# A change to a kernel

A Trainium2 kernel in raw Bass. Each change is traced through the code before it is run; then its result is given, and at the end why.

## The inputs

From the reference program:

~~~python
kernel_name = 'mk_adj_ffn_d1_adj_r2_e482e7'
~~~

The reference program's inputs, by name, type and shape:

~~~text
x: float32 [16, 512, 128]
adj: float32 [512, 512]
L0_gnn_W1: float32 [128, 128]
L0_gnn_b1: float32 [128]
L0_gnn_W2: float32 [128, 128]
L0_gnn_b2: float32 [128]
L0_ffn_W1: float32 [128, 512]
L0_ffn_b1: float32 [512]
L0_ffn_Wg: float32 [512, 8]
L0_ffn_bg: float32 [8]
L0_ffn_Wd: float32 [8, 512, 128]
L0_ffn_bd: float32 [8, 128]
~~~

## The kernel

This version passes the check below. Parts that the changes do not touch are left out, as marked.

~~~python
from contextlib import ExitStack
import concourse.bass as bass
import concourse.mybir as mybir
F32 = mybir.dt.float32
I32 = mybir.dt.int32
ALU = mybir.AluOpType
ACT = mybir.ActivationFunctionType
AX = mybir.AxisListType.X
P = 128
N = 512
NC = N // P
class Order:
    def __init__(self, engine, sem):
        self.engine, self.sem, self.n = engine, sem, 0
    def then(self, instruction):
        instruction.then_inc(self.sem, 1)
        self.n += 1
        self.engine.wait_ge(self.sem, self.n)
    def lag(self, instruction):
        instruction.then_inc(self.sem, 1)
        self.n += 1
        if self.n > 1:
            self.engine.wait_ge(self.sem, self.n - 1)
    def plain(self, instruction):
        instruction.then_inc(self.sem, 1)
        self.n += 1
        return self.n
    def upto(self, number):
        self.engine.wait_ge(self.sem, number)
    def settle(self):
        self.engine.wait_ge(self.sem, self.n)
    def restart(self):
        self.engine.sem_clear(self.sem)
        self.n = 0
class Mem:
    def __init__(self, nc, ctx, prefix=""):
        self.nc, self.ctx, self.prefix = nc, ctx, prefix
    def sb(self, name, shape, dtype=F32):
        return self.ctx.enter_context(self.nc.sbuf_tensor(self.prefix + name, shape, dtype))
    def ps(self, name, shape, dtype=F32):
        return self.ctx.enter_context(self.nc.psum_tensor(self.prefix + name, shape, dtype))
    def sem(self, name):
        return self.ctx.enter_context(self.nc.semaphore(self.prefix + name))
def constants(nc, G):
    with ExitStack() as ctx:
        M = Mem(nc, ctx)
# ... lines 47 to 50 left out
        conv = M.sem("converted")
        block = ctx.enter_context(nc.Block())
        @block.gpsimd
        def _(pool):
            nc.gpsimd.iota(ramp[:], [[1, N]], base=0, channel_multiplier=0).then_inc(iota_done, 1)
            nc.gpsimd.iota(rowi[:], [[P, NC]], base=0, channel_multiplier=1).then_inc(iota_done, 1)
            pool.wait_ge(ident_zero, 1)
            nc.gpsimd.affine_select(out=G.ident[:], in_=G.ident[:], compare_op=ALU.not_equal, fill=1.0,
                                    base=0, pattern=[[-1, P]], channel_multiplier=1).then_inc(ident_done, 1)
            pool.wait_ge(ident_done, 1)
        @block.vector
        def _(dve):
            nc.vector.memset(G.ident[:], 0.0).then_inc(ident_zero, 1)
            nc.vector.memset(G.ones[:], 1.0).then_inc(ones_done, 1)
            nc.vector.memset(G.V[:], 0.0).then_inc(ones_done, 1)
            dve.wait_ge(ones_done, 2)
            dve.wait_ge(iota_done, 2)
            nc.vector.tensor_copy(G.colnum[:], ramp[:]).then_inc(conv, 1)
            nc.vector.tensor_copy(G.rownum[:], rowi[:]).then_inc(conv, 1)
# ... lines 70 to 77 stand in the diff
        A = G.A
        dg = M.sb("dg", [P, NC, P])
        s = M.sb("small", [P, 10, NC])
        cs = M.ps("cs", [P, NC])
        rb = M.ps("rb", [P, N])
        tr = M.ps("tr", [P, NC, N])
        loaded, dchain = M.sem("adj_loaded"), M.sem("dve_order")
# ... lines 85 to 87 left out
        block = ctx.enter_context(nc.Block())
        rs, dd, deg, pos, inv, y, t, y2, dr = (s[:, i, :] for i in range(9))
        @block.sync
        def _(sp):
            sp.dma_start(A[:], adj.rearrange("(c p) n -> p c n", p=P)).then_inc(loaded, 16)
        @block.tensor
        def _(pe):
# ... lines 95 to 109 left out
        def _(act):
            act.wait_ge(dsq, 1)
            nc.scalar.activation(y, inv, ACT.Sqrt).then_inc(rooted, 1)
        @block.vector
        def _(dve):
# ... lines 115 to 139 left out
            dve.sem_inc(diag_ready, 1)
            dve.wait_ge(bcast, 1)
            for c in range(NC):
# ... lines 143 to 145 left out
                o.then(nc.vector.scalar_tensor_tensor(dcc, G.ident[:], dr[:, c:c + 1], dcc, ALU.mult, ALU.add))
            dve.sem_inc(scaled, 1)
            dve.wait_ge(transposed, 1)
            for c in range(NC):
# ... lines 150 to 399 stand in the diff
class Leaf:
    def __init__(self, M):
        f = lambda n, *shape: M.sb("leaf_" + n, [1, *shape])
        self.d, self.e2, self.am, self.nb = f("d", LEAF), f("e2", LEAF), f("am", LEAF), f("nb", LEAF)
# ... lines 404 to 406 left out
        self.w, self.pick, self.pw = f("w", 3, LEAF), f("pick", 3, LEAF), f("pw", LEAF)
        self.s, self.half, self.minus = f("s", 16), f("half", 2), f("minus", 2)
        self.tm, self.track, self.sign = f("tm", 2), f("track", 64, 2), f("sign", 2)
# ... lines 410 to 418 stand in the diff
    order.then(g.memset(Lf.bb[:], TINY))
    order.then(g.memset(Lf.w[:], 0.0))
    order.then(g.memset(Lf.pick[:], 0.0))
    order.then(g.memset(Lf.track[:], 1.0))
    order.then(g.memset(Lf.track[:, :, 1], 0.0))
# ... lines 424 to 430 stand in the diff
    d, e2, w, pick, pw, s = Lf.d, Lf.e2, Lf.w, Lf.pick, Lf.pw, Lf.s
    tt, ts = nc.gpsimd.tensor_tensor, nc.gpsimd.tensor_scalar
    then = order.then
    flag, dlt, h, rt, ab, wi, sg, f1 = (s[:, i:i + 1] for i in range(8))
    half, mone = Lf.half[:, 0:1], Lf.minus[:, 0:1]
# ... lines 436 to 464 left out
    first, mu = Lf.tm[:, 0:1], Lf.tm[:, 1:2]
# ... lines 466 to 470 left out
    am, nb, bb, q, qi, gam, p = Lf.am, Lf.nb, Lf.bb, Lf.q, Lf.qi, Lf.gam, Lf.p
# ... lines 472 to 490 left out
def leaf_finish(nc, G, order):
    Lf = G.leaf
    tt, ts = nc.gpsimd.tensor_tensor, nc.gpsimd.tensor_scalar
    then = order.then
    a, b = Lf.track[:, :, 0], Lf.track[:, :, 1]
    then(ts(b, b, -1.0, Lf.d[:, 0:1], ALU.mult, ALU.add))
    then(tt(a, a, b, ALU.mult))
    then(ts(a, a, 0.0, 2.0, ALU.is_ge, ALU.mult))
    then(ts(a, a, -1.0, None, ALU.add))
    for width in (32, 16, 8, 4, 2, 1):
        then(tt(Lf.track[:, 0:width, 0], Lf.track[:, 0:width, 0], Lf.track[:, width:2 * width, 0], ALU.mult))
    then(ts(Lf.sign[:, 0:1], Lf.s[:, 0:1], -2.0, 1.0, ALU.mult, ALU.add))
    then(tt(Lf.sign[:, 0:1], Lf.sign[:, 0:1], Lf.track[:, 0:1, 0], ALU.mult))
HALF = P // 2
MID = N // 2
POINTS = 15
GROUPS = N // HALF
LANES = GROUPS * POINTS
GRID = HALF * LANES
PASSES = 3
TURN = 32
# ... lines 512 to 514 left out
SUM_ROWS = 4
PAIR_ROWS = 2 * SUM_ROWS
STEPS = 8
def eigenvalues(nc, G):
    with ExitStack() as ctx:
        M = Mem(nc, ctx, "ev_")
        v = nc.vector
        BF = mybir.dt.bfloat16
# ... lines 523 to 525 left out
        sgn = M.sb("sgn", [P, 2, TURN + 1, LANES], BF)
# ... lines 527 to 530 left out
        lo = M.sb("lo", [P, GROUPS])
# ... lines 532 to 536 left out
        sc = M.sb("sc", [P, LANES])
# ... lines 538 to 542 left out
        part = M.sb("part", [P, LANES // 2])
# ... lines 544 to 553 left out
        order_s = M.sem("order")
# ... lines 555 to 562 left out
        block = ctx.enter_context(nc.Block())
        top, bottom = slice(0, HALF), slice(HALF, P)
        flat = lambda a: a.rearrange("p g j -> p (g j)")
# ... lines 566 to 746 left out
        M = Mem(nc, ctx, "vec_")
# ... lines 748 to 761 left out
        part = M.sb("part", [P, N])
# ... lines 763 to 769 left out
        order_s, chain_s = M.sem("order"), M.sem("chain")
        pick_s, max_s, total_s, root_s = M.sem("pick_s"), M.sem("max_s"), M.sem("total_s"), M.sem("root_s")
        block = ctx.enter_context(nc.Block())
# ... lines 773 to 775 left out
        def _(pe):
            pe.wait_ge(pick_s, 1)
            nc.tensor.matmul(lmax[:], G.ones[:], pick[:], start=True, stop=True).then_inc(max_s, 1)
        @block.scalar
        def _(act):
            act.wait_ge(total_s, 1)
            nc.scalar.activation(inv, total, ACT.Sqrt).then_inc(root_s, 1)
# ... lines 783 to 932 left out
        M = Mem(nc, ctx, "bt_")
        v, V, Y = nc.vector, G.V, G.U
# ... lines 935 to 946 left out
        order_s, root_in, rooted = M.sem("order"), M.sem("root_in"), M.sem("rooted")
        y_ready, scaled_s = M.sem("y_ready"), M.sem("scaled")
        pe_s, dve_s = M.sem("pe_done"), M.sem("dve_done")
        block = ctx.enter_context(nc.Block())
        levels = 6
        @block.scalar
        def _(act):
            act.wait_ge(root_in, 1)
            nc.scalar.activation(rt[:], G.tau_b[:], ACT.Sqrt).then_inc(rooted, 1)
# ... lines 956 to 1057 left out
D = 128
# ... lines 1059 to 1061 left out
    mean, var, root, rec, tmp = (st[:, i, 0:rows] for i in range(5))
    wide = lambda a: a.unsqueeze(2).broadcast_to([P, rows, D])
# ... lines 1064 to 1085 left out
def graph_layer(nc, G):
    with ExitStack() as ctx:
        M = Mem(nc, ctx, "gnn_")
# ... lines 1089 to 1096 left out
        py = M.ps("py", [P, 2, N])
        order_s, root_in, rooted = M.sem("order"), M.sem("root_in"), M.sem("rooted")
        f_s, agg_s, a_s, h_s, hr_s, o_s, of_s = (M.sem(n) for n in
            ("f_ready", "agg_ready", "agg_copied", "h_ready", "h_copied", "o_ready", "o_copied"))
        y_s, yf_s = M.sem("y_ready"), M.sem("y_added")
        block = ctx.enter_context(nc.Block())
        GB = N // D
# ... lines 1104 to 1129 left out
        def _(act):
            with act.Fori(0, B) as t:
                act.wait_ge(root_in, t + 1)
                nc.scalar.activation(st[:, 2, :], st[:, 1, :], ACT.Sqrt).then_inc(rooted, 1)
                act.wait_ge(agg_s, t + 1)
                nc.scalar.copy(aT[:], pagg[:]).then_inc(a_s, 1)
                act.wait_ge(h_s, t + 1)
                nc.scalar.activation(hT[:], ph[:], ACT.Relu, bias=G.gb1[:]).then_inc(hr_s, 1)
        @block.vector
        def _(dve):
            dve.wait_ge(G.x_loaded, 16 * NC)
            dve.wait_ge(G.w_loaded, 16 * G.n_loads)
            with dve.Fori(0, B) as t:
                o = Order(dve, order_s)
                o.restart()
                xb = X[:, :, bass.ds(t, 1), :].rearrange("p c b d -> p c (b d)")
# ... lines 1146 to 1153 left out
            for c in range(NC):
                for q in range(B // GB):
                    dve.wait_ge(y_s, i + 1)
                    xs = X[:, c, q * GB:(q + 1) * GB, :].rearrange("p b d -> p (b d)")
# ... lines 1158 to 1161 left out
E = 8
def expert_layer(nc, G, out):
    with ExitStack() as ctx:
        M = Mem(nc, ctx, "ffn_")
# ... lines 1166 to 1174 left out
        sel = M.sb("sel", [P, NC, E])
# ... lines 1176 to 1179 left out
        pT, pH, pB = M.ps("pT", [P, N]), M.ps("pH", [P, 2, N]), M.ps("pB", [P, NC, D])
        pL = pT[:, 0:NC * E].rearrange("p (c e) -> p c e", c=NC)
# ... lines 1182 to 1188 stand in the diff
        @block.tensor
        def _(pe):
            with pe.Fori(0, B) as t:
# ... lines 1192 to 1196 left out
                for j in range(JH):
                    if j > 1:
                        pe.wait_ge(S["h_copied"], t * JH + j - 1)
                    nc.tensor.matmul(pH[:, j % 2, :], G.fW1[:, j * P:(j + 1) * P], xT[:], start=True,
                                     stop=True).then_inc(S["h_ready"], 1)
# ... lines 1202 to 1225 left out
        def _(act):
            with act.Fori(0, B) as t:
                act.wait_ge(root_in, t + 1)
                nc.scalar.activation(st[:, 2, :], st[:, 1, :], ACT.Sqrt).then_inc(rooted, 1)
                act.wait_ge(S["xT_ready"], t + 1)
                nc.scalar.copy(xT[:], pT[:]).then_inc(S["xT_copied"], 1)
                for j in range(JH):
                    act.wait_ge(S["h_ready"], t * JH + j + 1)
                    nc.scalar.activation(hT[:, j, :], pH[:, j % 2, :], ACT.Gelu, bias=G.fb1[:, j:j + 1]).then_inc(S["h_copied"], 1)
                act.wait_ge(S["exp_in"], t + 1)
                nc.scalar.activation(ex[:], lg[:], ACT.Exp).then_inc(S["exp_done"], 1)
                act.wait_ge(S["wT_ready"], t + 1)
# ... lines 1238 to 1244 stand in the diff
                xb = X[:, :, bass.ds(t, 1), :].rearrange("p c b d -> p c (b d)")
                return normalise_stages(nc, o, lambda: dve.wait_ge(rooted, t + 1), lambda: dve.sem_inc(root_in, 1),
                                        xb, f[:], sq[:], st, NC)
            def batch(t, stages):
                top, den, pm, m2 = (mx[:, i, :] for i in range(4))
# ... lines 1250 to 1253 left out
                dve.sem_inc(S["exp_in"], 1)
# ... lines 1255 to 1263 left out
                dve.sem_inc(S["w_ready"], 1)
                xc = lambda c: X[:, c, bass.ds(t, 1), :].rearrange("p b d -> p (b d)")
                for c in range(NC):
# ... lines 1267 to 1271 left out
                    dve.sem_inc(S["y_taken"], 1)
                    if c < len(stages):
                        stages[c]()
                        if c == len(stages) - 1:
                            dve.sem_inc(S["f_ready"], 1)
                dve.wait_ge(S["bias_ready"], t + 1)
                for c in range(NC):
                    o.then(v.tensor_tensor(xc(c), acc[:, c, :], pB[:, c, :], ALU.add))
                dve.sem_inc(S["finished"], 1)
            dve.sem_inc(S["y_taken"], 2)
            for stage in layernorm(0, o):
                stage()
            dve.sem_inc(S["f_ready"], 1)
            with dve.Fori(0, B - 1) as t:
# ... lines 1286 to 1293 stand in the diff
            with sp.Fori(0, B) as t:
                sp.wait_ge(S["finished"], t + 1)
                sp.dma_start(out_v[:, bass.ds(t, 1), :, :].rearrange("p b c d -> p (b c) d"),
                             X[:, :, bass.ds(t, 1), :].rearrange("p c b d -> p c (b d)")).then_inc(S["stored"], 16)
            sp.wait_ge(S["stored"], 16 * B)
def load_everything(nc, G, x, gW1, gb1, gW2, gb2, fW1, fb1, fWg, fbg, fWd, fbd):
    block_ctx = ExitStack()
    with block_ctx as ctx:
        block = ctx.enter_context(nc.Block())
        @block.sync
        def _(sp):
# ... lines 1305 to 1323 left out
def build(nc, x, adj, gW1, gb1, gW2, gb2, fW1, fb1, fWg, fbg, fWd, fbd, out):
    with ExitStack() as ctx:
        M = Mem(nc, ctx)
        G = Globals()
        G.ident = M.sb("ident", [P, P])
        G.ones = M.sb("ones", [P, P])
        G.colnum = M.sb("colnum", [P, N])
        G.rownum = M.sb("rownum", [P, NC])
        G.rowprev = M.sb("rowprev", [P, NC])
        G.rowprev2 = M.sb("rowprev2", [P, NC])
        G.V = M.sb("V", [P, NC, N])
        G.d_b = M.sb("d_b", [P, N])
        G.e_b = M.sb("e_b", [P, N])
# ... lines 1337 to 1345 stand in the diff
        G.fb1, G.fWg, G.fbg, G.fbd = M.sb("fb1", [P, NC]), M.sb("fWg", [P, NC, E]), M.sb("fbg", [P, E]), M.sb("fbd", [E, D])
# ... lines 1347 to 1354 stand in the diff
        load_everything(nc, G, x, gW1, gb1, gW2, gb2, fW1, fb1, fWg, fbg, fWd, fbd)
        back_transform(nc, G)
# ... lines 1357 to 1360 left out
def kernel(**inputs):
# ... lines 1362 to 1367 left out
    for name in _INS:
        a = _np.ascontiguousarray(inputs[name])
        arrays[f"in_{name}"] = a
        args.append(nc.dram_tensor(f"in_{name}", a.shape, _mybir.dt.from_np(a.dtype), kind="ExternalInput").ap())
# ... lines 1372 to 1375 left out
~~~

## The check

Each version is built for the chip and then run in the instruction-level simulator with its race detector on. The run must end, and the outputs must be finite and agree with the reference within bounds. A version can fail by a data race, a semaphore race, a deadlock, NaN or inf, wrong values, a read of memory that it has not written, or a refusal by the build. The simulator fills memory that was never written with NaN and refuses most reads of bytes that still belong to an earlier tile.

## Change 1, to the kernel above

~~~diff
--- before.py
+++ after.py
@@ -70,8 +70,7 @@
             dve.wait_ge(conv, 2)
             nc.vector.tensor_scalar(G.rowprev[:], G.rownum[:], -1.0, None, ALU.add).then_inc(conv, 1)
             nc.vector.tensor_scalar(G.rowprev2[:], G.rownum[:], -2.0, None, ALU.add).then_inc(conv, 1)
-            nc.vector.memset(G.Apad[:, :, N:], 0.0).then_inc(conv, 1)
-            dve.wait_ge(conv, 5)
+            dve.wait_ge(conv, 4)
 def normalised_laplacian(nc, G, adj):
     with ExitStack() as ctx:
         M = Mem(nc, ctx)
@@ -150,250 +149,346 @@
                 o.then(nc.vector.tensor_tensor(A[:, c, :], A[:, c, :], tr[:, c, :], ALU.add))
                 o.then(nc.vector.tensor_scalar(A[:, c, :], A[:, c, :], 0.5, None, ALU.mult))
 NB_PANEL = 8
-FILL_NORM, FILL_COLUMN = 2560, 3072
-def householder(nc, G, b):
-    W = NC - b
-    j0, NB = b * P, N - b * P
-    nb, panels = NB_PANEL, P // NB_PANEL
-    mid = j0 + (W // 2) * P
-    parts = [(j0, mid), (mid, N)] if W > 1 else [(j0, N)]
-    np_ = len(parts)
-    A, ident, ones, rownum, rowprev = G.A, G.ident, G.ones, G.rownum, G.rowprev
+COLUMNS = N - 1
+NUDGE = 1e-11
+FILL_DOTS, FILL_NEXT, FILL_PANEL = 1024, 1024, 1024
+def shape_of(k):
+    return (k + 1) // P, NC - (k + 1) // P, (k + 1) % P
+def parts_of(w0):
+    W = NC - w0
+    mid = (w0 + W // 2) * P
+    return [(w0 * P, mid), (mid, N)] if W > 1 else [(w0 * P, N)]
+def tridiagonalise(nc, G):
+    nb = NB_PANEL
+    A, ident, ones = G.A, G.ident, G.ones
     with ExitStack() as ctx:
-        M = Mem(nc, ctx, f"h{b}_")
-        panel = M.sb("panel", [P, W, 3, nb])
-        panelT = M.sb("panelT", [2 * nb, 2, NB])
-        vpad = M.sb("vpad", [P, W, 32])
-        before = M.sb("before", [P, 1])
-        xs = M.sb("xs", [P, 3, W])
-        signed = M.sb("signed", [P, W])
-        toh = M.sb("toh", [P, W])
-        g = M.sb("g", [P, W])
-        vm = M.sb("vm", [P, W])
-        tp = M.sb("tp", [P, 2, W])
-        onehot = M.sb("onehot", [P, 2, W])
-        below = M.sb("below", [P, 2, W])
-        mv1 = M.sb("mv1", [P, 2, W + 1])
-        mv2 = M.sb("mv2", [P, 3, 2, W])
-        T = M.sb("T", [P, 2, W, 2 * nb])
-        C = M.sb("C", [P, 2, W, 2 * nb])
-        cd = M.sb("cd", [P, 2, 2 * nb])
-        cor = M.sb("cor", [P, 2, W])
+        M = Mem(nc, ctx, "h_")
+        VW = M.sb("VW", [P, NC, 2, 2 * nb])
+        panelT = M.sb("panelT", [2 * nb, 2, N])
+        vp = M.sb("vp", [P, NC, 32])
+        junk = M.sb("junk", [P, 2, NC])
+        mvn = M.sb("mvn", [P, 2])
+        mvd = M.sb("mvd", [P, 3])
+        below = M.sb("below", [P, P, NC])
+        pivot = M.sb("pivot", [P, P, NC])
+        xtm = M.sb("xtm", [P, NC])
+        rym = M.sb("rym", [P, NC])
+        y = M.sb("y", [P, NC])
+        a_col = M.sb("a_col", [P, NC])
+        m1 = M.sb("m1", [P, NC])
+        m2 = M.sb("m2", [P, NC])
+        C = M.sb("C", [P, 2, NC, 2 * nb])
+        cor = M.sb("cor", [P, 2, NC])
         rows = M.sb("rows", [P, N])
-        sel = M.sb("sel", [P, 1])
+        zr = M.sb("zr", [P, 2 * nb])
+        sel = M.sb("sel", [P, NC])
+        guard = M.sb("guard", [P, 1])
         zeros = M.sb("zeros", [P, N], mybir.dt.bfloat16)
-        sa = M.sb("sa", [P, 2])
-        pd = M.sb("pd", [P, 3])
         sc = M.sb("sc", [P, 12])
-        upd = M.ps("upd", [P, W, N])
-        trp = M.ps("trp", [P, 2, N])
+        sg, root, rcp, tw, den, r, op, c0, c1, c2, z1, hh = (sc[:, i:i + 1] for i in range(12))
+        z2 = M.sb("z2", [P, 1])
+        trailing = M.ps("trailing", [P, NC - 1, N])
         prow = M.ps("prow", [P, 2, N])
-        psd, ps2 = trp[:, 0, 0:4 * W * nb], trp[:, 0, 4 * W * nb:4 * W * nb + 6 * W]
-        pcol, ps1 = trp[:, 1, 0:W], trp[:, 1, W:W + 2 * (W + 1)]
-        names = ("dve_order", "setup", "mv1_ready", "sums_ready", "norm_in", "norm_ready", "v_ready", "products_ready",
-                 "rows_ready", "rows_copied", "panel_sums_ready", "pcol_ready", "mv2_ready", "dots_ready",
-                 "panel_full", "transposed", "transposes_copied", "updates_ready", "A_updated",
-                 "stored")
-        names += (("leaf_order",) if LEAF_SWEEPS[b] else ())
+        dve_bank, norm_bank, z_bank = M.ps("dve_bank", [P, N]), M.ps("norm_bank", [P, N]), M.ps("z_bank", [P, N])
+        pcol, pd = dve_bank[:, 0:NC], dve_bank[:, NC:NC + 2]
+        nrm = norm_bank[:, 0:2]
+        zz, pdw = z_bank[:, 0:4 * nb].rearrange("p (a j) -> p a j", a=2), z_bank[:, 4 * nb:4 * nb + 3]
+        upd = lambda i: trailing[:, i - 1, :] if i else prow[:, 1, :]
+        spare = trailing[:, NC - 2, :]
+        names = ("dve_order", "act_order", "setup", "first_entry", "first_sum", "first_stored", "x_ready", "norm_in",
+                 "norm_ready", "root_ready", "scalars_ready", "v_ready", "rows_ready", "rows_copied", "zrow_ready",
+                 "zrow_copied", "z_ready", "pcol_ready", "dots_in", "dots_ready", "w_dots_ready", "dots_taken", "h_ready", "w_ready",
+                 "transposed", "transposes_copied", "updates_ready", "A_updated", "leaf_order")
         S = {n: M.sem(n) for n in names}
-        root, rcp, twice, sgn, sig, den, tau, htau, v1, k1, h = (sc[:, i:i + 1] for i in range(11))
         block = ctx.enter_context(nc.Block())
+        panels = [k for k in range(COLUMNS) if k % nb == nb - 1 and k + 1 < COLUMNS]
+        ended = lambda k: k // nb
+        parts_before = [0]
+        for k in range(COLUMNS):
+            parts_before.append(parts_before[-1] + (2 if shape_of(k)[1] > 2 else 0))
+        z_before = [0]
+        zrow_before = [0]
+        for k in range(COLUMNS):
+            z_before.append(z_before[-1] + (1 if k % nb else 0))
+            zrow_before.append(zrow_before[-1] + (1 if k % nb and shape_of(k)[1] > 2 else 0))
+        adds_before = {}
+        adds = 0
+        for k in panels:
+            adds_before[k] = adds
+            adds += len(parts_of(shape_of(k + 1)[0]))
         def keep_clock(columns):
             while columns > 0:
                 n = min(columns, N)
-                nc.tensor.matmul(upd[:, 0, 0:n], zeros[:, 0:P], zeros[:, 0:n], start=True, stop=True)
+                nc.tensor.matmul(spare[:, 0:n], zeros[:, 0:P], zeros[:, 0:n], start=True, stop=True)
                 columns -= n
         @block.tensor
         def _(pe):
+            mm = nc.tensor.matmul
+            def end_of_panel(k):
+                w1 = shape_of(k + 1)[0]
+                pe.wait_ge(S["w_ready"], k + 1)
+                for half in range(2):
+                    for i in range(w1, NC):
+                        last = nc.tensor.transpose(prow[0:2 * nb, half, i * P:(i + 1) * P],
+                                                   VW[:, i, half, :], ident[:])
+                    last.then_inc(S["transposed"], 1)
+                keep_clock(FILL_PANEL)
+                pe.wait_ge(S["transposes_copied"], 2 * (ended(k) + 1))
+                for i in range(w1, NC):
+                    last = mm(upd(i)[:, w1 * P:N], panelT[:, 0, i * P:(i + 1) * P], panelT[:, 1, w1 * P:N],
+                              start=True, stop=True)
+                    last.then_inc(S["updates_ready"], 1)
+            pe.wait_ge(S["first_entry"], 1)
+            mm(pdw[:, 0:1], ones[:], mvd[:, 0:1], start=True, stop=True).then_inc(S["first_sum"], 1)
             pe.wait_ge(S["setup"], 1)
-            with pe.Fori(0, panels) as q:
-                for t in range(nb):
-                    s = q * nb + t
-                    pe.wait_ge(S["mv1_ready"], s + 1)
-                    nc.tensor.matmul(ps1, ones[:], mv1[:].rearrange("p a c -> p (a c)"),
-                                     start=True, stop=True).then_inc(S["sums_ready"], 1)
-                    keep_clock(FILL_NORM)
-                    pe.wait_ge(S["v_ready"], s + 1)
+            for k in range(COLUMNS):
+                w0, W, p = shape_of(k)
+                n = 2 * (k % nb)
+                parts = parts_of(w0)
+                VWn, WVn = VW[:, :, 0, 0:n], VW[:, :, 1, 0:n]
+                def norm():
+                    pe.wait_ge(S["norm_in"], k + 1)
+                    mm(nrm, ones[:], mvn[:], start=True, stop=True).then_inc(S["norm_ready"], 1)
+                def pivot_row():
+                    return mm(zz[:, 1, 0:n], ident[:, p:p + 1].broadcast_to([P, P]), WVn[:, w0, :],
+                              start=True, stop=True)
+                def updated(part):
+                    if n == 0 and k:
+                        pe.wait_ge(S["A_updated"], adds_before[k - 1] + part + 1)
+                pe.wait_ge(S["x_ready"], k + 1)
+                if n == 0:
+                    norm()
+                    if k:
+                        end_of_panel(k - 1)
+                if W > 2:
                     for part, (lo, hi) in enumerate(parts):
+                        updated(part)
                         for i in range(W):
-                            last = nc.tensor.matmul(prow[32 * i:32 * i + 32, part, lo:hi], vpad[:, i, :],
-                                                    A[:, b + i, lo:hi], start=True, stop=True)
+                            last = mm(prow[32 * i:32 * i + 32, part, lo:hi], vp[:, w0 + i, :], A[:, w0 + i, lo:hi],
+                                      start=True, stop=True)
                         last.then_inc(S["rows_ready"], 1)
-                        if part == 0:
-                            pe.wait_ge(S["products_ready"], s + 1)
-                            nc.tensor.matmul(psd, ones[:], T[:].rearrange("p g w j -> p (g w j)"),
-                                             start=True, stop=True).then_inc(S["panel_sums_ready"], 1)
+                        if n and part == 0:
+                            norm()
+                    if n:
+                        pe.wait_ge(S["rows_copied"], parts_before[k] + 1)
+                        pe.wait_ge(S["w_ready"], k)
+                        for i in range(W):
+                            last = mm(prow[32 * i:32 * i + 32, 0, 0:n], vp[:, w0 + i, :], WVn[:, w0 + i, :],
+                                      start=True, stop=True)
+                        last.then_inc(S["zrow_ready"], 1)
+                        pe.wait_ge(S["dots_taken"], k)
+                        pivot_row()
                     for part, (lo, hi) in enumerate(parts):
-                        pe.wait_ge(S["rows_copied"], np_ * s + part + 1)
+                        pe.wait_ge(S["rows_copied"], parts_before[k] + part + 1)
+                        if n and part:
+                            pe.wait_ge(S["zrow_copied"], zrow_before[k] + 1)
+                            mm(zz[:, 0, 0:n], sel[:, W - 1:W].broadcast_to([P, P]), zr[:, 0:n],
+                               start=True, stop=True).then_inc(S["z_ready"], 1)
                         for c in range(lo // P, hi // P):
-                            last = nc.tensor.matmul(pcol[:, c - b:c - b + 1], rows[:, c * P:(c + 1) * P], sel[:],
-                                                    start=True, stop=True)
+                            last = mm(pcol[:, c:c + 1], rows[:, c * P:(c + 1) * P], sel[:, W - 1:W],
+                                      start=True, stop=True)
                     last.then_inc(S["pcol_ready"], 1)
-                    pe.wait_ge(S["mv2_ready"], s + 1)
-                    nc.tensor.matmul(ps2, ones[:], mv2[:].rearrange("p a g c -> p (a g c)"),
-                                     start=True, stop=True).then_inc(S["dots_ready"], 1)
-                    keep_clock(FILL_COLUMN)
-                pe.wait_ge(S["panel_full"], q + 1)
-                for half in range(2):
-                    for i in range(W):
-                        last = nc.tensor.transpose(trp[0:2 * nb, half, i * P:(i + 1) * P],
-                                                   panel[:, i, half:half + 2, :].rearrange("p a j -> p (a j)"),
-                                                   ident[:])
-                    last.then_inc(S["transposed"], 1)
-                pe.wait_ge(S["transposes_copied"], 2 * q + 2)
-                for i in range(W):
-                    nc.tensor.matmul(upd[:, i, 0:NB], panelT[:, 0, i * P:(i + 1) * P], panelT[:, 1, :],
-                                     start=True, stop=True).then_inc(S["updates_ready"], 1)
-                pe.wait_ge(S["A_updated"], q + 1)
+                else:
+                    for part in range(W):
+                        updated(part)
+                        for i in range(W):
+                            last = mm(pcol[:, w0 + part:w0 + part + 1], A[:, w0 + i, (w0 + part) * P:(w0 + part + 1) * P],
+                                      vp[:, w0 + i, 0:1], start=(i == 0), stop=(i == W - 1))
+                        if n and part == 0:
+                            norm()
+                    last.then_inc(S["pcol_ready"], 1)
+                    if n:
+                        pe.wait_ge(S["w_ready"], k)
+                        pe.wait_ge(S["dots_taken"], k)
+                        pivot_row()
+                        for i in range(W):
+                            last = mm(zz[:, 0, 0:n], vp[:, w0 + i, 0:1].broadcast_to([P, P]), WVn[:, w0 + i, :],
+                                      start=(i == 0), stop=(i == W - 1))
+                        last.then_inc(S["z_ready"], 1)
+                keep_clock(FILL_DOTS)
+                pe.wait_ge(S["dots_in"], k + 1)
+                mm(pd, ones[:], mvd[:, 0:2], start=True, stop=True).then_inc(S["dots_ready"], 1)
+                if k:
+                    pe.wait_ge(S["dots_taken"], k)
+                mm(pdw, ones[:], mvd[:], start=True, stop=True).then_inc(S["w_dots_ready"], 1)
+                keep_clock(FILL_NEXT)
         @block.scalar
         def _(act):
-            with act.Fori(0, panels) as q:
-                for t in range(nb):
-                    s = q * nb + t
-                    k = s + j0
-                    act.wait_ge(S["norm_in"], s + 1)
-                    nc.scalar.activation(root, sa[:, 0:1], ACT.Sqrt).then_inc(S["norm_ready"], 1)
-                    act.wait_ge(S["v_ready"], s + 1)
-                    nc.scalar.copy(G.V[:, b:NC, bass.ds(k, 1)].rearrange("p c o -> p (c o)"), vpad[:, :, 0])
-                    for part, (lo, hi) in enumerate(parts):
-                        act.wait_ge(S["rows_ready"], np_ * s + part + 1)
-                        nc.scalar.copy(rows[0:32 * W, lo:hi], prow[0:32 * W, part, lo:hi]).then_inc(S["rows_copied"], 1)
-                    act.wait_ge(S["mv2_ready"], s + 1)
-                    nc.scalar.copy(G.e_b[:, bass.ds(k, 1)], sig).then_inc(S["stored"], 1)
-                    nc.scalar.copy(G.tau_b[:, bass.ds(k, 1)], tau).then_inc(S["stored"], 1)
-                    act.wait_ge(S["mv1_ready"], s + 2)
-                    nc.scalar.copy(G.d_b[:, bass.ds(k, 1)], pd[:, 2:3]).then_inc(S["stored"], 1)
-                for half in range(2):
-                    act.wait_ge(S["transposed"], 2 * q + half + 1)
-                    nc.scalar.copy(panelT[:, half, :], trp[0:2 * nb, half, 0:NB]).then_inc(S["transposes_copied"], 1)
-        if LEAF_SWEEPS[b]:
-            @block.gpsimd
-            def _(pool):
-                if b == 1:
-                    leaf_start(nc, G, pool, Order(pool, S["leaf_order"]))
-                done = sum(LEAF_SWEEPS[:b])
-                with pool.Fori(0, LEAF_SWEEPS[b]) as t:
-                    o = Order(pool, S["leaf_order"])
+            o = Order(act, S["act_order"])
+            copy, line = nc.scalar.copy, nc.scalar.activation
+            def scalars_of_w(k):
+                act.wait_ge(S["w_dots_ready"], k + 1)
+                o.then(line(z1, pdw[:, 2:3], ACT.Identity, scale=c2))
+                o.then(line(z2[:], pdw[:, 1:2], ACT.Identity, scale=c1, bias=z1))
+                line(hh, pdw[:, 0:1], ACT.Identity, scale=c0, bias=z2[:]).then_inc(S["h_ready"], 1)
+                copy(G.t1_b[:, k:k + 1], pdw[:, 0:1]).then_inc(S["dots_taken"], 1)
+            act.wait_ge(S["first_sum"], 1)
+            copy(G.d_b[:, 0:1], pdw[:, 0:1]).then_inc(S["first_stored"], 1)
+            for k in range(COLUMNS):
+                w0, W, p = shape_of(k)
+                n = 2 * (k % nb)
+                if n == 0:
+                    o.settle()
                     o.restart()
-                    leaf_sweep(nc, G, o, t + done)
-                if done + LEAF_SWEEPS[b] == SWEEPS:
-                    leaf_finish(nc, G, o)
+                if k:
+                    scalars_of_w(k - 1)
+                def square_root():
+                    act.wait_ge(S["norm_ready"], k + 1)
+                    line(root, nrm[:, 0:1], ACT.Sqrt, bias=guard[:]).then_inc(S["root_ready"], 1)
+                if n == 0:
+                    square_root()
+                    if k:
+                        act.wait_ge(S["transposed"], 2 * ended(k - 1) + 1)
+                        w1 = shape_of(k)[0]
+                        copy(panelT[:, 0, w1 * P:N], prow[0:2 * nb, 0, w1 * P:N]).then_inc(S["transposes_copied"], 1)
+                if W > 2:
+                    for part, (lo, hi) in enumerate(parts_of(w0)):
+                        act.wait_ge(S["rows_ready"], parts_before[k] + part + 1)
+                        copy(rows[0:32 * W, lo:hi], prow[0:32 * W, part, lo:hi]).then_inc(S["rows_copied"], 1)
+                        if n and part == 0:
+                            square_root()
+                    if n:
+                        act.wait_ge(S["zrow_ready"], zrow_before[k] + 1)
+                        copy(zr[0:32 * W, 0:n], prow[0:32 * W, 0, 0:n]).then_inc(S["zrow_copied"], 1)
+                elif n:
+                    square_root()
+                act.wait_ge(S["scalars_ready"], k + 1)
+                o.plain(line(c0, G.tau_b[:, k:k + 1], ACT.Identity, scale=0.5))
+                o.then(line(c1, G.tau_b[:, k:k + 1], ACT.Identity, scale=G.s_b[:, k:k + 1]))
+                o.plain(line(c2, c1, ACT.Identity, scale=G.s_b[:, k:k + 1]))
+                act.wait_ge(S["v_ready"], k + 1)
+                o.then(copy(G.V[:, w0:NC, k], VW[:, w0:NC, 0, n]))
+            scalars_of_w(COLUMNS - 1)
+        @block.gpsimd
+        def _(pool):
+            pool.wait_ge(S["first_stored"], 1)
+            pool.wait_ge(S["dots_taken"], LEAF)
+            leaf_start(nc, G, pool, Order(pool, S["leaf_order"]))
+            with pool.Fori(0, SWEEPS) as t:
+                o = Order(pool, S["leaf_order"])
+                o.restart()
+                leaf_sweep(nc, G, o, t)
+            leaf_finish(nc, G, o)
         @block.vector
         def _(dve):
             dv = nc.vector
             o = Order(dve, S["dve_order"])
-            o.plain(dv.memset(rows[:], 0.0))
-            o.plain(dv.memset(zeros[:], 0.0))
-            o.plain(dv.memset(vpad[:], 0.0))
-            o.plain(dv.memset(panel[:], 0.0))
-            o.then(dv.memset(mv1[:], 0.0))
-            o.plain(dv.memset(mv1[:, 0, W:W + 1], 1e-24))
-            o.then(dv.memset(mv2[:], 0.0))
-            o.then(dv.memset(sel[:], 0.0))
-            for i in range(W):
-                o.then(dv.memset(sel[32 * i:32 * i + 1, :], 1.0))
-            rn, rp, rp2 = rownum[:, b:NC], rowprev[:, b:NC], G.rowprev2[:, b:NC]
-            x, xb = G.xcol[:, 0, b:NC], G.xcol[:, 1, b:NC]
-            def norm_inputs(kn):
-                dv.tensor_tensor(mv1[:, 0, 0:W], xb, xb, ALU.mult)
-                dv.scalar_tensor_tensor(mv1[:, 1, 0:W], rp2, kn, xb, ALU.is_equal,
-                                        ALU.mult).then_inc(S["mv1_ready"], 1)
-            if b == 0:
-                o.then(dv.tensor_copy(x, A[:, :, 0]))
-                o.then(dv.scalar_tensor_tensor(xb, rn, 0.0, x, ALU.is_gt, ALU.mult))
-            now = G.colnum[:, j0:j0 + 1]
-            o.plain(dv.tensor_scalar(below[:, 0, :], rn, now, None, ALU.is_gt))
-            o.plain(dv.tensor_scalar(below[:, 1, :], rp, now, None, ALU.is_gt))
-            o.plain(dv.tensor_scalar(onehot[:, 1, :], rn, now, None, ALU.is_equal))
-            o.then(dv.tensor_scalar(before[:], G.colnum[:, j0:j0 + 1], -1.0, None, ALU.add))
+            tt, ts, stt = dv.tensor_tensor, dv.tensor_scalar, dv.scalar_tensor_tensor
+            o.plain(tt(mvd[:, 0:1], A[:, 0, 0:1], ident[:, 0:1], ALU.mult))
+            o.settle()
+            dve.sem_inc(S["first_entry"], 1)
+            for tile in (rows, zeros, vp, VW, sel, zr, pivot):
+                o.plain(dv.memset(tile[:], 0.0))
+            o.plain(dv.memset(below[:], 1.0))
+            o.plain(dv.memset(guard[:], 1e-37))
+            o.settle()
+            for w in range(NC):
+                o.plain(dv.memset(sel[32 * w:32 * w + 1, w:NC], 1.0))
+            o.plain(dv.tensor_copy(pivot[:, :, 0], ident[:]))
+            o.then(ts(below[:, :, 0], G.colnum[:, 0:P], G.rownum[:, 0:1], None, ALU.is_lt))
+            dve.wait_ge(S["first_sum"], 1)
+            o.then(tt(vp[:, :, 0], A[:, :, 0], below[:, 0, :], ALU.mult))
+            stt(vp[:, :, 0], pivot[:, 0, :], NUDGE, vp[:, :, 0], ALU.mult, ALU.add).then_inc(S["x_ready"], 1)
+            dve.wait_ge(S["x_ready"], 1)
             dve.sem_inc(S["setup"], 1)
-            norm_inputs(before[:])
-            o = Order(dve, S["dve_order"])
-            v = vpad[:, :, 0]
-            VW = panel[:, :, 0:2, :].rearrange("p w a j -> p w (a j)")
-            WV = panel[:, :, 1:3, :].rearrange("p w a j -> p w (a j)")
-            wide, two_wide = [P, W, 2 * nb], [P, 2, W, 2 * nb]
-            with dve.Fori(0, panels) as q:
-                o.restart()
-                for t in range(nb):
-                    s = q * nb + t
-                    k = s + j0
-                    kn = G.colnum[:, bass.ds(k, 1)]
-                    now = t % 2
-                    if t:
-                        o.upto(mask_step)
-                    oh, B0, B1 = onehot[:, now, :], below[:, now, :], below[:, 1 - now, :]
-                    o.plain(dv.tensor_tensor(oh, B0, B1, ALU.subtract))
-                    dve.wait_ge(S["sums_ready"], s + 1)
-                    dv.reduce_sum(sa[:], ps1.rearrange("p (a c) -> p a c", a=2), AX).then_inc(S["norm_in"], 1)
-                    dv.tensor_tensor(mv2[:, 2, 0, :], onehot[:, 1 - now, :], x, ALU.mult)
-                    dve.wait_ge(S["norm_in"], s + 1)
-                    o.then(dv.tensor_scalar(sgn, sa[:, 1:2], 0.0, 0.5, ALU.is_ge, ALU.subtract))
-                    o.plain(dv.tensor_scalar(signed[:], oh, sgn, None, ALU.mult))
-                    dve.wait_ge(S["norm_ready"], s + 1)
-                    o.then(dv.reciprocal(rcp, root))
-                    o.then(dv.scalar_tensor_tensor(twice, rcp, sa[:, 0:1], root, ALU.mult, ALU.add))
-                    dv.scalar_tensor_tensor(v, signed[:], twice, xb, ALU.mult, ALU.add).then_inc(S["v_ready"], 1)
-                    o.plain(dv.tensor_tensor(sig, sgn, twice, ALU.mult))
-                    dv.tensor_tensor(T[:, 1, :, :], WV, oh.unsqueeze(2).broadcast_to(wide), ALU.mult)
-                    dve.wait_ge(S["v_ready"], s + 1)
-                    dv.tensor_tensor(T[:, 0, :, :], WV, v.unsqueeze(2).broadcast_to(wide),
-                                     ALU.mult).then_inc(S["products_ready"], 1)
+            def w_column(k):
+                w0, W, p = shape_of(k)
+                t = k % nb
+                dve.wait_ge(S["h_ready"], k + 1)
+                o.then(stt(m2[:, w0:NC], VW[:, w0:NC, 0, 2 * t], hh, m1[:, w0:NC], ALU.mult, ALU.subtract))
+                flat = VW[:].rearrange("p w a j -> p w (a j)")
+                first = 2 * t + 1
+                ts(flat[:, w0:NC, first:first + 2 * nb:2 * nb - 1], m2[:, w0:NC].unsqueeze(2).broadcast_to([P, W, 2]),
+                   G.tau_b[:, k:k + 1], None, ALU.mult).then_inc(S["w_ready"], 1)
+            def update(k):
+                w1 = shape_of(k + 1)[0]
+                dve.wait_ge(S["transposed"], 2 * ended(k) + 2)
+                dv.tensor_copy(panelT[:, 1, w1 * P:N], prow[0:2 * nb, 1, w1 * P:N]).then_inc(S["transposes_copied"], 1)
+                for part, (lo, hi) in enumerate(parts_of(w1)):
+                    for i in range(w1, NC):
+                        if part == 0:
+                            dve.wait_ge(S["updates_ready"], updates_before[k] + i - w1 + 1)
+                        last = tt(A[:, i, lo:hi], A[:, i, lo:hi], upd(i)[:, lo:hi], ALU.add)
+                        if i < NC - 1:
+                            o.plain(last)
+                    last.then_inc(S["A_updated"], 1)
+            updates_before, done = {}, 0
+            for k in panels:
+                updates_before[k] = done
+                done += shape_of(k + 1)[1]
+            for k in range(COLUMNS):
+                w0, W, p = shape_of(k)
+                t = k % nb
+                n = 2 * t
+                blocks = slice(w0, NC)
+                x = vp[:, blocks, 0]
+                s, tau = G.s_b[:, k:k + 1], G.tau_b[:, k:k + 1]
+                first = ident[:, p:p + 1]
+                if n == 0:
                     o.settle()
-                    o.then(dv.scalar_tensor_tensor(den, sa[:, 1:2], sig, sa[:, 0:1], ALU.mult, ALU.add))
-                    o.plain(dv.reciprocal(tau, den))
-                    dv.tensor_copy(panel[:, :, 0:3:2, t],
-                                   v.unsqueeze(2).broadcast_to([P, W, 2]))
-                    o.then(dv.tensor_tensor(v1, sa[:, 1:2], sig, ALU.add))
-                    dv.tensor_scalar(toh[:], oh, tau, None, ALU.mult)
-                    o.then(dv.tensor_scalar(k1, v1, tau, tau, ALU.mult, ALU.mult))
-                    dv.scalar_tensor_tensor(g[:], v, k1, toh[:], ALU.mult, ALU.subtract)
-                    dv.tensor_tensor(vm[:], v, B1, ALU.mult)
-                    o.plain(dv.tensor_scalar(htau, tau, 0.5, None, ALU.mult))
-                    dve.wait_ge(S["panel_sums_ready"], s + 1)
-                    o.then(dv.reduce_sum(cd[:], psd.rearrange("p (g w j) -> p g j w", g=2, w=W), AX))
-                    o.then(dv.tensor_tensor(C[:], VW.unsqueeze(1).broadcast_to(two_wide),
-                                            cd[:].unsqueeze(2).broadcast_to(two_wide), ALU.mult))
-                    o.then(dv.reduce_sum(cor[:], C[:], AX))
-                    dv.tensor_tensor(mv2[:, 0, 1, :], cor[:, 0, :], g[:], ALU.mult)
-                    dv.tensor_tensor(mv2[:, 1, 1, :], cor[:, 0, :], v, ALU.mult)
-                    o.plain(dv.tensor_tensor(xs[:, 0, :], cor[:, 1, :],
-                                             G.Apad[:, b:NC, bass.ds(k + 1, 1)].rearrange("p c o -> p (c o)"),
-                                             ALU.add))
-                    dve.wait_ge(S["pcol_ready"], s + 1)
-                    dv.tensor_tensor(mv2[:, 0, 0, :], pcol, g[:], ALU.mult)
-                    dv.tensor_tensor(mv2[:, 1, 0, :], pcol, v, ALU.mult).then_inc(S["mv2_ready"], 1)
-                    o.then(dv.tensor_tensor(tp[:, 0, :], pcol, cor[:, 0, :], ALU.add))
-                    o.then(dv.scalar_tensor_tensor(tp[:, 1, :], tp[:, 0, :], tau, B0,
-                                                   ALU.mult, ALU.mult))
-                    o.then(dv.scalar_tensor_tensor(xs[:, 1, :], tp[:, 1, :], v1, xs[:, 0, :],
-                                                   ALU.mult, ALU.subtract))
-                    o.plain(dv.tensor_tensor(xs[:, 2, :], xs[:, 1, :], B1, ALU.mult))
-                    dve.wait_ge(S["dots_ready"], s + 1)
-                    o.then(dv.reduce_sum(pd[:], ps2.rearrange("p (a c) -> p a c", a=3), AX))
-                    o.plain(dv.scalar_tensor_tensor(xb, vm[:], pd[:, 0:1], xs[:, 2, :], ALU.mult, ALU.subtract))
-                    o.lag(dv.scalar_tensor_tensor(x, v, pd[:, 0:1], xs[:, 1, :], ALU.mult, ALU.subtract))
-                    norm_inputs(kn)
-                    h_step = o.plain(dv.tensor_scalar(h, pd[:, 1:2], tau, htau, ALU.mult, ALU.mult))
-                    mask_step = o.plain(dv.tensor_scalar(B0, rp2, kn, None, ALU.is_gt))
-                    o.upto(h_step)
-                    o.plain(dv.scalar_tensor_tensor(panel[:, :, 1, t],
-                                                    v, h, tp[:, 1, :], ALU.mult, ALU.subtract))
-                o.settle()
-                dve.sem_inc(S["panel_full"], 1)
-                dve.wait_ge(S["transposed"], 2 * q + 2)
-                dv.memset(panel[:], 0.0)
-                for i in range(W):
-                    dve.wait_ge(S["updates_ready"], W * q + i + 1)
-                    a = A[:, b + i, j0:N]
-                    last = dv.tensor_tensor(a, a, upd[:, i, 0:NB], ALU.add)
-                last.then_inc(S["A_updated"], 1)
-                dve.wait_ge(S["A_updated"], q + 1)
-            dve.wait_ge(S["stored"], 3 * P)
-            o.then(dv.tensor_scalar(G.e_b[:, j0:j0 + P], G.e_b[:, j0:j0 + P], -1.0, None, ALU.mult))
+                    o.restart()
+                o.plain(stt(junk[:, 0, blocks], x, 1.0, x, ALU.mult, ALU.mult, accum_out=mvn[:, 0:1]))
+                o.then(tt(mvn[:, 1:2], vp[:, w0, 0:1], first, ALU.mult))
+                dve.sem_inc(S["norm_in"], 1)
+                if k:
+                    w_column(k - 1)
+                dve.wait_ge(S["root_ready"], k + 1)
+                o.then(dv.reciprocal(rcp, root))
+                o.plain(ts(sg, nrm[:, 1:2], 0.0, 0.5, ALU.is_ge, ALU.subtract))
+                o.then(stt(tw, rcp, nrm[:, 0:1], root, ALU.mult, ALU.add))
+                o.then(tt(s, sg, tw, ALU.mult))
+                o.plain(ts(den, s, nrm[:, 1:2], s, ALU.add, ALU.mult))
+                o.then(dv.reciprocal(r, s))
+                o.then(dv.reciprocal(tau, den))
+                dve.sem_inc(S["scalars_ready"], 1)
+                if n == 0 and k:
+                    update(k - 1)
+                flat = VW[:].rearrange("p w a j -> p w (a j)")
+                pair = [P, W, 2]
+                if n == 0 and k:
+                    dve.wait_ge(S["transposed"], 2 * ended(k - 1) + 2)
+                stt(flat[:, blocks, n:n + 2 * nb + 2:2 * nb + 1], pivot[:, p, 0:W].unsqueeze(2).broadcast_to(pair), s,
+                    x.unsqueeze(2).broadcast_to(pair), ALU.mult, ALU.add).then_inc(S["v_ready"], 1)
+                o.plain(stt(xtm[:, blocks], x, tau, below[:, p, 0:W], ALU.mult, ALU.mult))
+                if n:
+                    dve.wait_ge(S["z_ready"], z_before[k] + 1)
+                    wide = [P, 2, W, n]
+                    o.then(tt(C[:, :, blocks, 0:n], VW[:, blocks, 0, 0:n].unsqueeze(1).broadcast_to(wide),
+                              zz[:, :, 0:n].unsqueeze(2).broadcast_to(wide), ALU.mult))
+                    o.then(dv.reduce_sum(cor[:, :, blocks], C[:, :, blocks, 0:n], AX))
+                    o.plain(tt(a_col[:, blocks], cor[:, 1, blocks], A[:, blocks, k + 1], ALU.add))
+                    dve.wait_ge(S["pcol_ready"], k + 1)
+                    o.then(tt(y[:, blocks], pcol[:, blocks], cor[:, 0, blocks], ALU.add))
+                else:
+                    if k:
+                        dve.wait_ge(S["A_updated"], adds_before[k - 1] + len(parts_of(w0)))
+                        o.settle()
+                    o.plain(dv.tensor_copy(a_col[:, blocks], A[:, blocks, k + 1]))
+                    dve.wait_ge(S["pcol_ready"], k + 1)
+                    o.then(dv.tensor_copy(y[:, blocks], pcol[:, blocks]))
+                o.plain(stt(junk[:, 1, blocks], x, 1.0, y[:, blocks], ALU.mult, ALU.mult, accum_out=mvd[:, 0:1]))
+                o.plain(ts(mvd[:, 2:3], a_col[:, w0:w0 + 1], first, 0.5, ALU.mult, ALU.mult))
+                o.then(tt(mvd[:, 1:2], y[:, w0:w0 + 1], first, ALU.mult))
+                dve.sem_inc(S["dots_in"], 1)
+                o.then(stt(rym[:, blocks], y[:, blocks], r, below[:, p, 0:W], ALU.mult, ALU.mult))
+                if k + 1 < COLUMNS:
+                    w1, _, p1 = shape_of(k + 1)
+                    nudged = rym[:, w1:w1 + 1]
+                    o.plain(stt(nudged, ident[:, p1:p1 + 1], -NUDGE, nudged, ALU.mult, ALU.add))
+                o.then(stt(m1[:, blocks], a_col[:, blocks], s, y[:, blocks], ALU.mult, ALU.add))
+                dve.wait_ge(S["dots_ready"], k + 1)
+                o.then(ts(op, pd[:, 0:1], r, pd[:, 1:2], ALU.mult, ALU.add))
+                stt(x, xtm[:, blocks], op, rym[:, blocks], ALU.mult, ALU.subtract).then_inc(S["x_ready"], 1)
+                dve.wait_ge(S["x_ready"], k + 2)
+            o.restart()
+            dve.wait_ge(S["first_stored"], 1)
+            dve.wait_ge(S["dots_taken"], COLUMNS)
+            o.plain(ts(G.e_b[:, 0:COLUMNS], G.s_b[:, 0:COLUMNS], -1.0, None, ALU.mult))
+            o.then(dv.reciprocal(rows[:, 0:COLUMNS], G.s_b[:, 0:COLUMNS]))
+            o.then(tt(G.d_b[:, 1:N], G.t1_b[:, 0:COLUMNS], rows[:, 0:COLUMNS], ALU.mult))
+            o.then(tt(G.d_b[:, 1:N], G.d_b[:, 1:N], rows[:, 0:COLUMNS], ALU.mult))
 LEAF = 16
 CUTS = (16, 32, 64, 128, 256)
-LEAF_SWEEPS = (0, 18, 18, 0, 0)
 SWEEPS = 36
 EPS = 2.0 ** -24
 TINY = 1e-30
@@ -410,9 +505,12 @@
 def leaf_start(nc, G, pool, order):
     Lf = G.leaf
     g = nc.gpsimd
-    order.then(g.tensor_copy(Lf.d[:], G.d_b[0:1, 0:LEAF]))
-    order.then(g.memset(Lf.e2[:], 0.0))
-    order.then(g.tensor_tensor(Lf.e2[:, 0:LEAF - 1], G.e_b[0:1, 0:LEAF - 1], G.e_b[0:1, 0:LEAF - 1], ALU.mult))
+    order.then(g.tensor_copy(Lf.d[:, 0:1], G.d_b[0:1, 0:1]))
+    order.then(g.tensor_tensor(Lf.e2[:], G.s_b[0:1, 0:LEAF], G.s_b[0:1, 0:LEAF], ALU.mult))
+    order.then(g.memset(Lf.nb[:], -1.0))
+    order.then(g.tensor_tensor(Lf.am[:], Lf.e2[:], Lf.nb[:], ALU.pow))
+    order.then(g.tensor_tensor(Lf.d[:, 1:LEAF], G.t1_b[0:1, 0:LEAF - 1], Lf.am[:, 0:LEAF - 1], ALU.mult))
+    order.then(g.memset(Lf.e2[:, LEAF - 1:LEAF], 0.0))
     order.then(g.memset(Lf.s[:], 0.0))
     order.then(g.memset(Lf.half[:], 0.5))
     order.then(g.memset(Lf.minus[:], -1.0))
@@ -424,7 +522,7 @@
     for i in range(LEAF):
         order.then(g.memset(Lf.pw[:, i:i + 1], float(2 ** i)))
     a, last = Lf.x[:, 0:1], slice(LEAF - 1, LEAF)
-    order.then(g.tensor_scalar(a, G.e_b[0:1, last], -1.0, G.e_b[0:1, last], ALU.mult, ALU.max))
+    order.then(g.tensor_scalar(a, G.s_b[0:1, last], -1.0, G.s_b[0:1, last], ALU.mult, ALU.max))
     order.then(g.tensor_tensor(Lf.d[:, last], Lf.d[:, last], a, ALU.subtract))
 def leaf_sweep(nc, G, order, number):
     Lf = G.leaf
@@ -1182,7 +1280,8 @@
         pE = M.ps("pE", [P, 2, 2, N])
         order_s, root_in, rooted = M.sem("order"), M.sem("root_in"), M.sem("rooted")
         names = ("f_ready", "xT_ready", "xT_copied", "h_ready", "h_copied", "logits_ready", "exp_in", "exp_done",
-                 "w_ready", "wT_ready", "wT_copied", "bias_ready", "y_ready", "y_taken", "stored", "finished")
+                 "w_ready", "wT_ready", "wT_copied", "bias_ready", "y_ready", "y_taken", "stored", "finished",
+                 "setup", "last_batch")
         S = {n: M.sem(n) for n in names}
         block = ctx.enter_context(nc.Block())
         out_v = out.rearrange("b (c p) d -> p b c d", p=P)
@@ -1238,7 +1337,7 @@
                 nc.scalar.copy(wT[:], pT[0:E, :]).then_inc(S["wT_copied"], 1)
         @block.vector
         def _(dve):
-            o = Order(dve, order_s)
+            o = Order(dve, S["setup"])
             o.then(v.tensor_scalar(rank[:], G.colnum[:, 0:E], -1.0, float(E), ALU.mult, ALU.add))
             wide = lambda a: a.unsqueeze(2).broadcast_to([P, NC, E])
             def layernorm(t, o):
@@ -1286,8 +1385,7 @@
                 o = Order(dve, order_s)
                 o.restart()
                 batch(t, layernorm(t + 1, o))
-            o = Order(dve, order_s)
-            o.restart()
+            o = Order(dve, S["last_batch"])
             batch(B - 1, ())
         @block.sync
         def _(sp):
@@ -1337,9 +1435,8 @@
         G.tau_b = M.sb("tau_b", [P, N])
         G.lam = M.sb("lam", [P, NC])
         G.leaf = Leaf(M)
-        G.Apad = M.sb("A", [P, NC, N + 1])
-        G.A = G.Apad[:, :, 0:N]
-        G.xcol = M.sb("xcol", [P, 2, NC])
+        G.A = M.sb("A", [P, NC, N])
+        G.s_b, G.t1_b = M.sb("s_b", [P, N]), M.sb("t1_b", [P, N])
         G.YT = M.sb("YT", [P, NC, N])
         G.x_loaded, G.w_loaded, G.n_loads = M.sem("x_loaded"), M.sem("w_loaded"), 9 + E
         G.gW1, G.gW2, G.gb1, G.gb2 = M.sb("gW1", [P, D]), M.sb("gW2", [P, D]), M.sb("gb1", [P, 1]), M.sb("gb2", [P, D])
@@ -1347,8 +1444,7 @@
         G.U, G.UT = G.A, G.YT
         constants(nc, G)
         normalised_laplacian(nc, G, adj)
-        for b in range(NC):
-            householder(nc, G, b)
+        tridiagonalise(nc, G)
         eigenvalues(nc, G)
         eigenvectors(nc, G)
         G.X, G.fW1, G.fWd = M.sb("X", [P, NC, B, D]), M.sb("fW1", [P, HID]), M.sb("fWd", [P, NC, E * D])
~~~

### Trace

1. Hunks in order.
   - Constants: the `G.Apad` memset is dropped and the `conv` wait goes from 5 to 4.
   - The per-block `householder` becomes one unrolled `tridiagonalise` over 511 columns. It has new SBUF tiles, PSUM `trailing` (3 banks), `prow` (2), `dve_bank`, `norm_bank` and `z_bank`, and 29 semaphores.
   - `leaf_start` reads `G.s_b` and `G.t1_b`.
   - The expert layer gains semaphores `setup` and `last_batch`.
   - `G.A` loses its padding, `xcol` goes, and `s_b` and `t1_b` appear.

2. Constants. `conv` is raised by two copies and two `tensor_scalar`, which makes 4. The wait is 4, so it matches.

3. PSUM space: 3+2+1+1+1 = 8 banks of 2 KiB, exactly the whole. `upd(0)` is `prow[:, 1, :]` and `spare` is `trailing[:, 2, :]`, which is also `upd(3)`. Could `keep_clock` hit `upd(3)` while the vector engine adds it? After a panel end, PE passes `updated(part)` for every part. At W=4 and W=3 there are two parts, at W=2 two, and at W=1 one, equal to `len(parts_of(w0))`. The last part's `A_updated` follows the add of block 3, so the filler comes later.

4. `prow` at a panel end.
   - Transposes go to banks 0 and 1. Where W > 2, earlier ACT reads are covered by the `rows_copied` and `zrow_copied` waits.
   - ACT copies half 0 and the vector engine half 1. PE waits for `transposes_copied` at 2*(ended+1), which needs both, and only then writes `upd(0)` into bank 1.
   - Row products for part 1 write bank 1 only after `updated(1)`, so the adds have read it.

5. Panel indices. `VW` flattens to 32 columns.
   - v goes to n and n+17, with slice end n+18 ≤ 32 for n=14.
   - w goes to 2t+1 and 2t+16, with end 2t+17 ≤ 31.
   - Half 0 holds v,w and half 1 holds w,v, so the product is vwᵀ+wvᵀ.
   - At k=127, w0=1 while the rest of its panel used 0. `end_of_panel(127)` uses w1=1, so block 0 is not read.

6. The z bank shares `zz` and `pdw`.
   - PE writes `pdw` after `dots_in` k+1, when the vector engine's `o.then` on C has finished reading `zz`.
   - ACT reads `pdw` and raises `dots_taken`. PE waits for `dots_taken` k before `pivot_row` and before the next `pdw`.
   - For k=0 that wait is absent. Is ACT's copy of the first diagonal safe? ACT does the copy, then raises `root_ready`. The vector engine waits for that before `dots_in`, and PE waits for `dots_in`. ScalarE is strict FIFO, so the order holds.

7. `dve_bank`: `pcol` is read under `o.then` before `dots_in`, and `pd` is read under `o.then` before `x_ready`. The next `pcol` write follows `x_ready`. `norm_bank`: ACT reads it, then the vector engine reads after `root_ready`, so the two never meet there. The next norm waits for a later `norm_in`.

8. Overwrites in SBUF.
   - `mvd` for column k is rewritten after `w_column(k-1)` waited for `h_ready` k, which follows PE's `w_dots_ready`.
   - `vp` is rewritten after `dots_ready`, which is behind all PE reads of it.
   - `VW` slot 0 of a new panel is written after `transposed`.

9. Same-engine reads after writes on VectorE; the Trainium skill's "VectorE: DVE Perf Modes" says the pipeline drain does not make these safe. `rcp`, `tw`, `s`, `r`, `tau`, C, `cor`, `y`, `m1` and `op` all use `then`, and so does `rym` but for its nudge, which is `plain` and covered by the `then` of `m1`. `sg`, `den`, `a_col` and `mvd[2]` use `plain` and are covered by the next `then`. `xtm` is covered by later ones. The v write into `VW` has several awaited instructions before its next vector reader. ACT's z1, z2 and c1 are under `then`; c0 is covered by the c1 wait, and c2 by the V copy's wait.

10. Clears. The vector engine's restart at n==0 follows `o.settle()`, and the final one follows an awaited `then` of `op`. ACT settles first too. Pool's `leaf_start` awaits every instruction. No clear races a wait.

11. Deadlock at k=8.
    - PE: `x_ready` 9, norm, wait `w_ready` 8.
    - Vector engine: `norm_in` 9, then `w_column(7)` waits for `h_ready` 8.
    - ACT: `scalars_of_w(7)` needs `w_dots_ready` 8, issued at the end of k=7.
    - Then root, transposes, copies, updates and adds. The chain runs. At k=510, W=1, p=127: `pcol`, `z_ready` and dots all have their increments.

12. Algebra.
    - s = ±norm, and tau = 1/(s(s+x_p)).
    - H e_p = -x/s, so the next column is x·tau·(x·y/s + y_p) − y/s. The code gives `xtm*op - rym`.
    - The diagonal is xᵀAx/s², as in `t1_b` times r twice.
    - `hh` = tau/2·d0 + tau·s·d1 + tau·s²·(a/2), which agrees.
    - The first nudge uses `pivot[:, 0, :]`, row 0, rather than row 1. It adds 1e-11 outside the reflector's range, negligible beside a nonzero first column.

13. Leaf: Pool waits for `dots_taken` 16, so `s_b[0:16]` and `t1_b[0:15]` exist. `am` is e2 to the power −1. All operands are fp32 in SBUF.

14. Column 511. The old loops wrote `e_b` and `tau_b` at k=511; the new ones stop at 510. `nc.scalar.activation(rt[:], G.tau_b[:], ACT.Sqrt)` reads all 512. Does anyone write column 511? No printed line does. However, ACT first waits for `root_in` inside its own block, so something there precedes the root, possibly a write of `tau_b`. Those lines are left out, and so are the readers of `e_b`. This stays open, and it is the main doubt.

15. Expert layer. The setup order now lives on `setup`, and the loop clears only `order_s`, which nobody used before. The last batch starts at zero on `last_batch`. This removes clears and adds no hazard.

16. Weighing. Ordering, banks, indices and algebra close. The riskiest new access is `G.tau_b[:]` at column 511, which no printed line closes; only the `root_in` wait hints at preparation. If it is not prepared, an unwritten read would come first. The forecast is a pass, with that reservation.

Verdict before the run: it passes the check (chance of passing: 62 in 100).

### Result

The version passed the check. It also gave the right result on a Trainium2 chip.

## Why change 1 passed

A near version failed with a data race:

~~~text
RaceCondition: Single-core race (core 0)
READ(A) without proper synchronization with prior op WRITE(A) which is DVE instruction #278, but this READ is only synchronized with DVE instructions through #277.
Prior Instruction I-24871 : DVE TensorTensor wait:S[h_updates_ready]>=1 out=[dt.float32@A_set:[[2048, 128], [1, 256]]] in=[dt.float32@A_set:[[2048, 128], [1, 256]], dt.float32@h_prow_set+512:[[1024, 128], [1, 256]]] op=AluOpType.add  update:S[h_dve_order]++1
Current Instruction I-24885 : DVE TensorCopy out=[dt.float32@h_a_col_set:[[4, 128], [1, 4]]] in=[dt.float32@A_set+9:[[2048, 128], [512, 4]]]  update:S[h_dve_order]++1
~~~

From that version to this one:

~~~diff
--- before.py
+++ after.py
@@ -461,4 +461,7 @@
                     o.then(tt(y[:, blocks], pcol[:, blocks], cor[:, 0, blocks], ALU.add))
                 else:
+                    if k:
+                        dve.wait_ge(S["A_updated"], adds_before[k - 1] + len(parts_of(w0)))
+                        o.settle()
                     o.plain(dv.tensor_copy(a_col[:, blocks], A[:, blocks, k + 1]))
                     dve.wait_ge(S["pcol_ready"], k + 1)
~~~

The easiest place to break is the first column of a new panel, where the vector engine reads `A` soon after updating it. In `update`, every add except the last block's is `o.plain`. It raises `dve_order` without a wait, and the last block's add of each part raises `A_updated`. The next vector read of `A` is `dv.tensor_copy(a_col[:, blocks], A[:, blocks, k + 1])`.

This version first waits for `A_updated` at `adds_before[k - 1] + len(parts_of(w0))` and then calls `o.settle()`. At k=8 that is 0 + 2 for the last block's adds, and `settle` covers the plain adds.

The near version lacked both. Its message pairs I-24871, an add into the first 256 columns of `A` with `h_prow_set+512` as input, with I-24885, the copy from `A_set+9`, which is column 9 at k=8. The reader was synchronised only through #277, and the writer is #278.

The rule comes from the message and from the Trainium skill's "VectorE: DVE Perf Modes": the pipeline drain between two vector instructions does not make a read after a write safe, so a wait or an explicit drain is needed. Whether either added wait alone would be enough is not run.

The trace in hindsight. The forecast was right. The pass rested on steps 3 to 10, which close banks, overwrites and clears. Step 9 lists the vector engine's own reads after writes but leaves out `A`: the plain adds and the copy into `a_col`. Step 3 follows `A_updated` only to PE. So the line that the near version lacked was never weighed, and "Ordering, banks, indices and algebra close" in step 16 was wider than the work behind it. The doubt on column 511 in step 14 rested on left-out lines. The pass shows that it causes no failure in the check, without showing which line prepares it.

To carry over. When a blocked update leaves same-engine writes with increments but no wait, find the first later read of that buffer on the same engine, here the first column of a panel, and check that a wait or an explicit drain covers every one of those writes.
